# A change to a kernel

A Trainium2 kernel in raw Bass. Each change is traced through the code before it is run; then its result is given, and at the end why.

## The inputs

The reference program's inputs, by name, type and shape:

~~~text
L0_attn_x: float32 [2, 2048, 512]
L0_attn_q_w: float32 [512, 512]
L0_attn_k_w: float32 [32, 512]
L0_attn_v_w: float32 [32, 512]
L0_attn_o_w: float32 [512, 512]
L0_ffn_router_logits: float32 [512, 8]
L0_ffn_gating_einsum: float32 [8, 2, 512, 512]
L0_ffn_linear: float32 [8, 512, 512]
L0_ffn_per_expert_scale: float32 [8]
L0_ffn_router_scale: float32 [512]
L1_attn_W_in: float32 [512, 1536]
L1_attn_b_in: float32 [1536]
L1_attn_W_out: float32 [512, 512]
L1_attn_b_out: float32 [512]
L1_attn_gamma: float32 [512]
L1_attn_beta: float32 [512]
L1_ffn_gate_w: float32 [1408, 512]
L1_ffn_up_w: float32 [1408, 512]
L1_ffn_down_w: float32 [512, 1408]
L1_ffn_gate_s: float32 [1408]
L1_ffn_up_s: float32 [1408]
L1_ffn_down_s: float32 [512]
~~~

## The kernel

This version passes the check below. Parts that the changes do not touch are left out, as marked.

~~~python
from contextlib import ExitStack
import concourse.bass as bass
from concourse import mybir
F32 = mybir.dt.float32
F32R = mybir.dt.float32r
I32 = mybir.dt.int32
U32 = mybir.dt.uint32
ALU = mybir.AluOpType
ACT = mybir.ActivationFunctionType
AX = mybir.AxisListType
P = 128
B, S, D = 2, 2048, 512
T = B * S
NT = T // P
DC = D // P
E, H = 8, 512
# ... lines 17 to 20 left out
HEADS, HD = 16, 32
INTER = 1408
IC = INTER // P
# ... lines 24 to 28 left out
class Memory:
# ... lines 30 to 33 left out
    def sb(self, name, shape, dt=F32):
        return self.ctx.enter_context(self.nc.sbuf_tensor(f"{self.stage}_{name}", shape, dt))
    def ps(self, name, shape, dt=F32):
        return self.ctx.enter_context(self.nc.psum_tensor(f"{self.stage}_{name}_ps", shape, dt))
    def sem(self, name):
        handle = self.nc.alloc_semaphore(f"{self.stage}_{name}_sem")
        self.sems_held.append(handle)
# ... lines 41 to 64 left out
def setup_stage(nc, const):
    with ExitStack() as ctx:
        mem = Memory(nc, ctx, "setup")
        filled, picked = mem.sem("filled"), mem.sem("picked")
        block = ctx.enter_context(nc.Block())
        @block.gpsimd
        def _(pool):
            pool.memset(const["ident"][:], 0.0).then_inc(filled, 1)
            pool.memset(const["before"][:], 1.0).then_inc(filled, 1)
            pool.memset(const["ones"][:], 1.0).then_inc(filled, 1)
# ... lines 75 to 81 left out
def routing_stage(nc, stage, const, x, scale, logits_w, expert_scale, w_experts, box, yn, plan):
    with ExitStack() as ctx:
        mem = Memory(nc, ctx, stage)
# ... lines 85 to 132 left out
        whi_rdy, neg_rdy, wlo_in, next_in = mem.sem("whi_rdy"), mem.sem("neg_rdy"), mem.sems("wlo_in", 2), mem.sem("next_in")
# ... lines 134 to 140 left out
        block = ctx.enter_context(nc.Block())
        def piece(buf, n):
            return buf[:, n * WPIECE:(n + 1) * WPIECE]
        @block.sync
        def _(sp):
            def load(t, k):
                sp.dma_start(xb[:, k, :], x[bass.ds(t * P, P), :]).then_inc(x_in[k], 16)
            for t in range(NX):
                load(t, t)
                sp.sem_inc(y_st[t], 16)
            sp.dma_start(wl[:], logits_w).then_inc(w_in, 16)
            sp.dma_start(rs[:], scale).then_inc(w_in, 16)
# ... lines 153 to 159 left out
            for n in range(2 * WPIECES):
                arrived = raw_in[n] if n < WPIECES else next_in
                sp.dma_start(piece(box["lo"], n).bitcast(F32), w_experts[n // WPIECES, :, n % WPIECES, :]).then_inc(arrived, 16)
# ... lines 163 to 166 left out
        def _(pool):
# ... lines 168 to 193 left out
            for n in range(WPIECES):
                pool.wait_ge(neg_rdy, n + 1)
                pool.dma_start(piece(box["lo"], n).bitcast(F32), box["raw"][:, n % 2, :], accum_op=ALU.add).then_inc(wlo_in[n % 2], 16)
# ... lines 197 to 199 left out
        def _(act):
# ... lines 201 to 203 left out
            def step(t, k, i, last):
# ... lines 205 to 207 left out
                act.activation(yT[:, k % 2, :], tr[:, k % 2, :], ACT.Copy).then_inc(yT_rdy, 1)
                if not (isinstance(t, int) and t == 0):
                    keep(t - 1, (k - 1) % 2)
            def keep(t, k):
                act.wait_ge(lgT_rdy, t + 1)
                act.activation(lgT[0:E, bass.ds(t, 1), :], lgT_ps[k].unsqueeze(1), ACT.Copy).then_inc(lgT_kept, 1)
# ... lines 214 to 219 left out
            act.activation(small["egap"][:], small["gap"][:], ACT.Exp).then_inc(egap_rdy, 1)
            for n in range(WPIECES):
                act.wait_ge(raw_in[n], 16)
                act.activation(piece(box["hi"], n), piece(box["lo"], n).bitcast(F32), ACT.Copy).then_inc(whi_rdy, 1)
# ... lines 224 to 226 left out
                act.activation(box["raw"][:, n % 2, :], piece(box["hi"], n).bitcast(F32), ACT.Copy, scale=-1.0).then_inc(neg_rdy, 1)
        @block.tensor
        def _(pe):
            pe.sem_inc(yT_rdy, 4)
            pe.sem_inc(lgT_kept, 2)
            pe.wait_ge(wr_rdy, DC)
            def turn(t, k):
                pe.wait_ge(y_rdy, t + 1)
                pe.wait_ge(yT_rdy, t + 3)
                for c in range(DC):
                    ins = pe.transpose(tr[:, k % 2, c * P:(c + 1) * P], yb[:, k % NX, c * P:(c + 1) * P], const["ident"][:])
                ins.then_inc(tr_rdy, 1)
# ... lines 239 to 277 left out
        def _(dve):
# ... lines 279 to 298 left out
            def step(t, k, i, last):
# ... lines 300 to 305 left out
                dve.reciprocal(rstd[:, bass.ds(t, 1)], sd[:, bass.ds(t, 1)]).then_inc(rstd_rdy, 1)
# ... lines 307 to 355 left out
            dve.tensor_copy(plan["slot"][:].rearrange("p k t -> p (k t)"), slotf[:])
# ... lines 357 to 393 left out
def expert_stage(nc, stage, const, yn, ys, w_experts, box, plan):
    with ExitStack() as ctx:
        mem = Memory(nc, ctx, stage)
        w_hi, w_lo, raw = box["hi"], box["lo"], box["raw"]
        AHEAD = 4
# ... lines 399 to 409 left out
        at = mem.ps("at", [P, 2, H])
# ... lines 411 to 416 left out
        block = ctx.enter_context(nc.Block())
# ... lines 418 to 420 left out
        def _(pool):
# ... lines 422 to 433 left out
            def refill(j, e):
                with pool.If(e > 0):
# ... lines 436 to 439 left out
                    for n in range(WPIECES):
                        pool.wait_ge(raw_in[n % 2], read * (16 * WPIECES // 2) + 16 * (n // 2 + 1))
                        part = bass.ds(off + n * WPIECE, WPIECE)
                        pool.tensor_tensor(w_hi[:, part], raw[:, n % 2, :], const["ones"][:, 0:1].to_broadcast([P, WPIECE]), ALU.mult).then_inc(hi_w, 1)
# ... lines 444 to 450 left out
            pool.sem_inc(w_rdy, WPIECES)
# ... lines 452 to 455 left out
            for n in range(WPIECES):
                part = slice((WPIECES + n) * WPIECE, (WPIECES + n + 1) * WPIECE)
                raw_part = w_lo[:, part].bitcast(F32)
                pool.tensor_tensor(w_hi[:, part], raw_part, const["ones"][:, 0:1].to_broadcast([P, WPIECE]), ALU.mult).then_inc(hi_next, 1)
# ... lines 460 to 471 left out
        def _(sp):
            sp.sem_inc(st[0], 16)
            sp.sem_inc(st[1], 16)
# ... lines 475 to 481 left out
        def _(pe):
            warm(pe, const, tr[:, 0, 0:P], 10)
            used = pe.value_load(plan["used"][0:1, 0:1], min_val=FULL, max_val=NTL)
            def where_used(j, matmuls, done):
                if isinstance(j, int) and j >= FULL:
                    with pe.If(used > j):
                        matmuls()
                    with pe.Else():
                        pe.sem_inc(done, 1)
# ... lines 491 to 531 left out
            pe.sem_inc(xlo_rdy, 2)
            pe.sem_inc(alo_rdy, 2)
            pe.sem_inc(ac_rdy, 1)
            pe.sem_inc(dn_rdy, 2)
# ... lines 536 to 556 left out
        def _(act):
            def x_part(j, k):
                act.wait_ge(tr_rdy, j + 1)
                act.activation(x_hi[:, k, :], tr[:, k, :], ACT.Copy).then_inc(xhi_rdy, 1)
# ... lines 561 to 563 left out
            def a_part(j, k):
                act.wait_ge(at_rdy, j + 1)
                act.activation(a_hi[:, k, :], at[:, k, :], ACT.Copy).then_inc(ahi_rdy, 1)
            def out(j, k, i):
                act.wait_ge(dn_rdy, j + 3)
                act.wait_ge(st[k], 16 * (i + 1))
                act.activation(ob[:, k, :], dn[:, k, :], ACT.Copy).then_inc(ob_rdy, 1)
# ... lines 571 to 587 left out
        def _(dve):
# ... lines 589 to 594 left out
            def a_part(j, k):
                dve.wait_ge(ahi_rdy, j + 1)
                dve.tensor_tensor(a_lo[:, k, :], at[:, k, :], a_hi[:, k, :].bitcast(F32), ALU.subtract).then_inc(alo_rdy, 1)
# ... lines 598 to 610 left out
class Front:
    def __init__(self, mem, const, x, nx, ny, joined=None, x_new=None, ng=2):
        self.const, self.x, self.nx, self.ny, self.joined, self.x_to, self.ng = const, x, nx, ny, joined, x_new, ng
# ... lines 614 to 643 left out
    def gather(self, pool, begin=0, end=NT):
        ys, plan = self.joined
        for t in range(begin, end):
            if t >= self.ng:
                pool.wait_ge(self.x_rdy, t - self.ng + 1)
            for k in range(TOPK):
                pool.indirect_dma_start(
                    self.gb[:, t % self.ng, k, :], None, ys, bass.IndirectOffsetOnAxis(ap=plan["slot"][:, k, t:t + 1], axis=0),
# ... lines 652 to 670 left out
    def normalise(self, dve, t, k, i, ky, ahead):
# ... lines 672 to 678 left out
        dve.reciprocal(self.rstd[:, k % 2:k % 2 + 1], self.sd[:, k % 2:k % 2 + 1]).then_inc(self.rstd_rdy, 1)
# ... lines 680 to 687 left out
    def free(self, pe):
        pe.sem_inc(self.lo_rdy, 2)
    def turn(self, pe, t, k, ky):
        pe.wait_ge(self.y_rdy, t + 1)
        pe.wait_ge(self.lo_rdy, t + 1)
        for c in range(DC):
            ins = pe.transpose(self.tr[:, k % 2, c * P:(c + 1) * P], self.yb[:, ky, c * P:(c + 1) * P], self.const["ident"][:])
        ins.then_inc(self.tr_rdy, 1)
    def hi(self, act, t, k, to):
        act.wait_ge(self.tr_rdy, t + 1)
        act.activation(to, self.tr[:, k % 2, :].rearrange("p (c m) -> p c m", c=DC), ACT.Copy).then_inc(self.hi_rdy, 1)
# ... lines 699 to 706 left out
def projection_stage(nc, stage, const, x, x_new, joined, q_w, k_w, v_w, q_parts, kst, v, spare):
    with ExitStack() as ctx:
        mem = Memory(nc, ctx, stage)
        ys, plan = joined
        NQ = HEADS * HD
        NG, QC = NT // GA, NQ // P
        NX, NGB, NY, NQB = 8, 6, 2, 4
        AHEAD = GA
# ... lines 715 to 723 left out
        wkv_hi, wkv_lo = mem.sb("wkv_hi", [P, DC, 4 * HD], F32R), mem.sb("wkv_lo", [P, DC, 4 * HD], F32R)
        q_hi, q_lo = mem.sb("q_hi", [P, NQB, QW], F32R), mem.sb("q_lo", [P, NQB, QW], F32R)
        vT = mem.sb("vT", [HD, QW])
        tr = mem.ps("tr", [P, 2, D])
        q_ps = mem.ps("q", [P, 2, QW])
        kv_ps = mem.ps("kv", [P, QW])
        v_ps = mem.ps("v", [P, GA, HD])
# ... lines 731 to 735 left out
        block = ctx.enter_context(nc.Block())
# ... lines 737 to 739 left out
        def _(sp):
            def load(t):
                sp.dma_start(xb[:, t % NX, :], x[bass.ds(t * P, P), :]).then_inc(x_in[t % NX], 16)
            def keep(t):
                sp.wait_ge(sm["x_rdy"], t + 1)
                sp.dma_start(x_new[bass.ds(t * P, P), :], xb[:, t % NX, :]).then_inc(x_st[t % NX], 16)
# ... lines 746 to 749 left out
            def query(s):
                g, m, k = s // QC, s % QC, s % NQB
                sp.wait_ge(sm["qlo_rdy"], s + 1)
                for n, part in enumerate((q_hi, q_lo)):
# ... lines 754 to 756 left out
            for n in range(3):
                sp.dma_start(raw_kv[:, :, n * HD:(n + 1) * HD], k_w).then_inc(sm["kv_in"], 16)
            sp.dma_start(raw_kv[:, :, 3 * HD:], v_w).then_inc(sm["kv_in"], 16)
# ... lines 760 to 765 left out
            for t in range(AHEAD + 3):
                keep(t)
            for s in range(NT):
                if s + AHEAD + 3 < NT:
                    keep(s + AHEAD + 3)
# ... lines 771 to 781 left out
        def _(pool):
            def gather(t):
                if t >= NGB:
                    pool.wait_ge(sm["x_rdy"], t - NGB + 1)
                for k in range(TOPK):
                    pool.indirect_dma_start(
                        gb[:, t % NGB, k, :], None, ys, bass.IndirectOffsetOnAxis(ap=plan["slot"][:, k, t:t + 1], axis=0),
# ... lines 789 to 791 left out
            pool.memset(kst[96:98, :].bitcast(F32), 1.0).then_inc(sm["ones_rdy"], 1)
# ... lines 793 to 796 left out
        def _(pe):
            def turn(t):
                pe.wait_ge(sm["y_rdy"], t + 1)
                if t >= 2:
                    pe.wait_ge(sm["lo_rdy"], t - 1)
                for c in range(DC):
                    ins = pe.transpose(tr[:, t % 2, c * P:(c + 1) * P], yb[:, t % NY, c * P:(c + 1) * P], const["ident"][:])
                ins.then_inc(sm["tr_rdy"], 1)
            def keys_values(g):
# ... lines 806 to 812 left out
                for c in range(DC):
                    for n, (a, b) in enumerate(products((wkv_hi[:, c, :], wkv_lo[:, c, :]), (y_hi[:, g2, c, :], y_lo[:, g2, c, :]))):
                        ins = pe.matmul(kv_ps[:], a, b, start=(c == 0 and n == 0), stop=(c == DC - 1 and n == 2))
                ins.then_inc(sm["kv_rdy"], 1)
            def query(s):
# ... lines 818 to 820 left out
                for c in range(DC):
# ... lines 822 to 824 left out
                    for n, (a, b) in enumerate(products(wq, (y_hi[:, g2, c, :], y_lo[:, g2, c, :]))):
                        ins = pe.matmul(q_ps[:, s % 2, :], a, b, start=(c == 0 and n == 0), stop=(c == DC - 1 and n == 2))
                ins.then_inc(sm["q_rdy"], 1)
            def values(g):
# ... lines 829 to 831 left out
                for j in range(GA):
                    ins = pe.transpose(v_ps[:, j, :], vT[:, j * P:(j + 1) * P], const["ident"][0:HD, 0:HD])
                ins.then_inc(sm["v_rdy"], 1)
            for t in range(AHEAD):
                turn(t)
            keys_values(0)
            for s in range(NT):
                if s + AHEAD < NT:
                    turn(s + AHEAD)
# ... lines 841 to 846 left out
        def _(act):
# ... lines 848 to 852 left out
            def normalise(t):
# ... lines 854 to 856 left out
                act.activation(yb[:, t % NY, :], xb[:, t % NX, :], ACT.Identity, bias=shift[:, t % 2:t % 2 + 1], scale=rs[:, t % 2:t % 2 + 1]).then_inc(sm["y_rdy"], 1)
            def high(t):
# ... lines 859 to 861 left out
                act.activation(tile_of(y_hi, t), tr[:, t % 2, :].rearrange("p (c m) -> p c m", c=DC), ACT.Copy).then_inc(sm["hi_rdy"], 1)
            def weights_kv():
                act.wait_ge(sm["kv_in"], 64)
                act.activation(wkv_hi[:], raw_kv, ACT.Copy).then_inc(sm["kvhi_rdy"], 1)
            def weights_q(c):
                act.wait_ge(w_in[c], 16)
                act.activation(wq_hi[:, c, :], raw_q[:, c, :], ACT.Copy).then_inc(sm["qwhi_rdy"], 1)
            def keys_values(g):
                act.wait_ge(sm["kv_rdy"], g + 1)
                act.activation(kst[0:3 * HD, g * QW:(g + 1) * QW], kv_ps[0:3 * HD, :], ACT.Copy).then_inc(sm["khi_rdy"], 1)
                if g:
                    act.wait_ge(sm["v_rdy"], g)
                act.activation(vT[:], kv_ps[3 * HD:, :], ACT.Copy).then_inc(sm["vT_rdy"], 1)
            def values(g):
                act.wait_ge(sm["v_rdy"], g + 1)
                act.activation(v[:, g * GA:(g + 1) * GA, :], v_ps[:], ACT.Copy).then_inc(sm["v_kept"], 1)
            def query(s):
# ... lines 879 to 882 left out
                act.activation(q_hi[:, k, :], q_ps[:, s % 2, :], ACT.Copy).then_inc(sm["qhi_rdy"], 1)
# ... lines 884 to 919 left out
        def _(dve):
# ... lines 921 to 932 left out
            def scales(t):
# ... lines 934 to 937 left out
                dve.reciprocal(rs[:, k:k + 1], sd[:, k:k + 1]).then_inc(sm["rs_rdy"], 1)
# ... lines 939 to 949 left out
            def keys(g):
                dve.wait_ge(sm["khi_rdy"], g + 1)
                kl = kst[HD:2 * HD, g * QW:(g + 1) * QW]
                dve.tensor_tensor(kl, kv_ps[HD:2 * HD, :], kl.bitcast(F32), ALU.subtract).then_inc(sm["klo_rdy"], 1)
# ... lines 954 to 969 left out
            scales(3)
            weights_q(0)
            low(1)
            weights_q(1)
            low(2)
            weights_q(2)
            low(3)
            weights_q(3)
            front(4)
            front(5)
            scales(4)
            front(6)
            scales(5)
            for s in range(NT):
                if s + AHEAD + 3 < NT:
                    front(s + AHEAD + 3)
                if s + AHEAD + 2 < NT:
                    scales(s + AHEAD + 2)
                if s + AHEAD < NT:
                    low(s + AHEAD)
                if s % QC == 1:
                    keys(s // QC)
                if s:
                    query(s - 1)
            query(NT - 1)
QT = S // P
# ... lines 996 to 1002 stand in the diff
HPAIRS = PAIRS // 2
QUADS = (1, 3, 5)
LAG_QUAD = 3
# ... lines 1006 to 1012 stand in the diff
        mem = Memory(nc, ctx, stage)
        qst = mem.sb("qst", [P, 2, HEADS, P], F32R)
        pt = mem.sb("pt", [P, RING, HALF * P])
        pairs = mem.sb("pairs", [P, HPAIRS, HALF * P])
        mx = mem.sb("mx", [P, HEADS, KBLOCKS])
        neg = mem.sb("neg", [P, HALF])
        msplit = mem.sb("msplit", [P, 2, HALF], F32R)
# ... lines 1020 to 1035 stand in the diff
        BATCHES = N * UNITS // BATCH
        PIECES_ALL = 2 * N * UNITS
# ... lines 1038 to 1043 stand in the diff
                for lag in (LAG_QUAD, LAG_SUM):
                    half, j = divmod(p - lag, HPAIRS)
                    if 0 <= half < HALVES and (j in QUADS if lag == LAG_QUAD else j > QUADS[-1]):
                        due.append((half, j))
            return due
        def sums_until(half, j):
            return half * SUMS + (QUADS.index(j | 1) + 1 if j <= QUADS[-1] else len(QUADS) + j - QUADS[-1])
        @block.sync
        def _(sp):
            def load(x):
                n, h = divmod(x, 2)
                k = n % 2
                for r, part in enumerate((0, 0, 1)):
                    src = q_parts[part, h * HALF * HD:(h + 1) * HALF * HD, n * P:(n + 1) * P].rearrange("(h d) q -> d h q", d=HD)
                    sp.dma_start(qst[r * HD:(r + 1) * HD, k, h * HALF:(h + 1) * HALF, :].bitcast(F32), src).then_inc(q_in[k][h], 16)
            def maxima(x):
                n, h = divmod(x, 2)
                sp.wait_ge(mT_kept, x + 1)
                for part in range(2):
                    row = KROWS + part
                    sp.dma_start(qst[row:row + 1, n % 2, h * HALF:(h + 1) * HALF, :].bitcast(F32),
                                 mT[part * HALF:(part + 1) * HALF, :]).then_inc(m_in[h], 16)
            for x in range(4):
                load(x)
            for c in range(DC):
                sp.dma_start(raw[:, c, :], o_w[:, c, :]).then_inc(w_in, 16)
            maxima(0)
            for x in range(HALVES):
                if x + 1 < HALVES:
                    maxima(x + 1)
                if x + 4 < HALVES:
                    sp.wait_ge(s_rdy, HPIECES * (x + 1))
# ... lines 1076 to 1084 stand in the diff
                kt, g = divmod(r, 2)
                if r == 0:
                    pe.wait_ge(m_in[h], n * 32 + 32)
# ... lines 1088 to 1094 stand in the diff
                n, h = divmod(half, 2)
# ... lines 1096 to 1124 stand in the diff
                else:
# ... lines 1126 to 1157 stand in the diff
            act.sem_inc(pair_rdy, RING // 2)
# ... lines 1159 to 1164 stand in the diff
                if g == 0:
# ... lines 1166 to 1172 stand in the diff
                pool.wait_ge(whi_rdy, c + 1)
                pool.tensor_tensor(w_lo[:, c, :], raw[:, c, :], w_hi[:, c, :].bitcast(F32), ALU.subtract)
            for p in range(N * PAIRS):
# ... lines 1176 to 1182 stand in the diff
                    pool.dma_start(pairs[:, j - 1, :], pairs[:, j, :], accum_op=ALU.add).then_inc(quad_in[QUADS.index(j)], 16)
        @block.vector
        def _(dve):
            dve.sem_inc(mT_rdy, 1)
            def maxi(a):
                half, r = divmod(a, HPIECES)
# ... lines 1189 to 1198 stand in the diff
                dve.wait_ge(neg_rdy, 2 * half + 2)
                dve.tensor_tensor(msplit[:, 1, :], neg[:], msplit[:, 0, :].bitcast(F32), ALU.subtract).then_inc(ms_rdy, 1)
            def keep(half):
                n, h = divmod(half, 2)
# ... lines 1203 to 1249 stand in the diff
        NX = 4
        a_hi = mem.sb("a_hi", [P, 2, D], F32R)
        a_lo = mem.sb("a_lo", [P, 2, D], F32R)
        xb = mem.sb("xb", [P, NX, D])
        ob = mem.sb("ob", [P, 2, D])
        pr = mem.ps("pr", [P, 2, D])
        x_in, st = mem.sems("x_in", NX), mem.sems("st", 2)
        hi_rdy, lo_rdy, pr_rdy, ob_rdy = (mem.sem(n) for n in ("hi_rdy", "lo_rdy", "pr_rdy", "ob_rdy"))
        block = ctx.enter_context(nc.Block())
        def rows(t):
            return attn[:, bass.ds(t, 1)].rearrange("p a h m -> p a (h m)")
        @block.sync
        def _(sp):
            def load(t, k):
                sp.dma_start(xb[:, k, :], x[bass.ds(t * P, P), :]).then_inc(x_in[k], 16)
            for k in range(2):
                sp.sem_inc(st[k], 16)
            for t in range(NX):
                load(t, t)
            def step(t, k, i, last):
                sp.wait_ge(ob_rdy, t + 3)
                sp.dma_start(x_new[bass.ds(t * P, P), :], ob[:, k % 2, :]).then_inc(st[k % 2], 16)
                if not last:
                    load(t + NX, k)
            looped(sp, NT, NX, step)
            for k in range(2):
                sp.wait_ge(st[k], 16 * (NT // 2 + 1))
        @block.scalar
        def _(act):
            act.sem_inc(pr_rdy, 2)
            def step(t, k, i, last):
                act.wait_ge(pr_rdy, t + 1)
                act.activation(a_hi[:, k % 2, :].unsqueeze(1), rows(t), ACT.Copy).then_inc(hi_rdy, 1)
# ... lines 1283 to 1298 left out
        def _(pe):
            pe.sem_inc(ob_rdy, 2)
            def step(t, k, i, last):
                pe.wait_ge(lo_rdy, t + 1)
                pe.wait_ge(ob_rdy, t + 1)
                for c in range(DC):
                    cut = slice(c * P, (c + 1) * P)
                    for n, (a, b) in enumerate(products((a_hi[:, k % 2, cut], a_lo[:, k % 2, cut]), (w_hi[:, c, :], w_lo[:, c, :]))):
# ... lines 1307 to 1311 left out
def ffn_stage(nc, stage, const, x, x_new, joined, w_gate, w_up, w_down, gate_s, up_s, down_s, x_out):
    with ExitStack() as ctx:
        mem = Memory(nc, ctx, stage)
# ... lines 1315 to 1322 left out
        HALVES = -(-IC // 2)
        rb, ob = mem.sb("rb", [P, GF, D]), mem.sb("ob", [P, GF, D])
        gs, us, ds_ = mem.sb("gs", [P, IC]), mem.sb("us", [P, IC]), mem.sb("ds", [P, D])
        diff, total, flag = mem.sb("diff", [P, 3 * HALVES]), mem.sb("total", [P, 1]), mem.sb("flag", [1, 1], I32)
        gu = mem.ps("gu", [P, 2, 2, FW])
        dn = mem.ps("dn", [P, GF, D])
# ... lines 1329 to 1333 left out
        gu_rdy, sg_rdy, h_rdy, hhi_rdy, hlo_rdy, dn_rdy, o_half, o_rdy = (
            mem.sem(n) for n in ("gu_rdy", "sg_rdy", "h_rdy", "hhi_rdy", "hlo_rdy", "dn_rdy", "o_half", "o_rdy"))
        block = ctx.enter_context(nc.Block())
        NG = NT // GF
        res = x_new if joined else x
        AHEAD = 3
# ... lines 1340 to 1354 left out
        def _(sp):
# ... lines 1356 to 1376 left out
            for g in range(NG):
                for j in range(GF):
                    sp.wait_ge(o_rdy, g * GF + (j + 1))
# ... lines 1380 to 1384 left out
                for j in range(GF):
                    sp.wait_ge(o_rdy, g * GF + (j + 3))
# ... lines 1387 to 1409 left out
        def _(pe):
            f.free(pe)
            pe.sem_inc(h_rdy, 2)
            pe.sem_inc(o_rdy, 2)
            pe.sem_inc(hlo_rdy, 2)
            def turn(g):
                for j in range(GF):
                    f.turn(pe, g * GF + j, j, j)
            def passes(a, b, low):
                return [(x, y) for x, y, is_low in zip(*zip(*products(a, b)), (False, True, False)) if low or not is_low]
            def up(g, g2, m, low):
                k = (g2 * IC + m) % 2
                pe.wait_ge(h_rdy, g * IC + (m + 1))
                for q, (hi, lo) in enumerate(((wg_hi, wg_lo), (wu_hi, wu_lo))):
                    for c in range(DC):
                        ab = passes((y_hi[:, g2, c, :], y_lo[:, g2, c, :]), (hi[:, m, c * P:(c + 1) * P], lo[:, m, c * P:(c + 1) * P]), low)
                        for n, (y, w) in enumerate(ab):
                            ins = pe.matmul(gu[:, k, q, :], w, y, start=(c == 0 and n == 0), stop=(c == DC - 1 and n == len(ab) - 1))
                ins.then_inc(gu_rdy, 1)
            def compare():
                pe.wait_ge(diff_rdy, 2)
                pe.wait_ge(h_rdy, IC + 1)
                pe.matmul(gu[0:1, 1, 0, 0:1], const["ones"][:, 0:1], total[:], start=True, stop=True).then_inc(diff_rdy, 1)
            def down(g, j, low, first=False):
                pe.wait_ge(o_rdy, g * GF + (j + 1))
                for m in range(IC):
# ... lines 1436 to 1443 left out
                    for n, (a, b) in enumerate(ab):
                        ins = pe.matmul(dn[:, j, :], a, b, start=(m == 0 and n == 0), stop=(m == IC - 1 and n == len(ab) - 1))
                ins.then_inc(dn_rdy, 1)
            def step(g, g2, low):
# ... lines 1448 to 1450 left out
                if exists(g + 1):
                    turn(g + 1)
# ... lines 1453 to 1455 left out
            turn(0)
# ... lines 1457 to 1461 left out
            turn(1)
# ... lines 1463 to 1474 left out
        def _(act):
# ... lines 1476 to 1478 left out
            def high(m):
                act.wait_ge(gu_in[m], 32)
                act.activation(wu_hi[:, m, :], raw_u[:, m, :], ACT.Copy).then_inc(whi_u, 1)
# ... lines 1482 to 1491 left out
            def gate(g, m):
                k = (g * IC + m) % 2
                act.wait_ge(gu_rdy, g * IC + (m + 1))
                act.activation(sg[:, k, :], gu[:, k, 0, :], ACT.Silu, scale=gs[:, m:m + 1]).then_inc(sg_rdy, 1)
            def part(g, m):
                act.wait_ge(h_rdy, g * IC + (m + 3))
                act.activation(h_hi[:, m, :], hf[:, (g * IC + m) % 2, :], ACT.Copy).then_inc(hhi_rdy, 1)
# ... lines 1499 to 1525 left out
            for q in range(HALVES):
                if q == HALVES - 2:
# ... lines 1528 to 1545 left out
        def _(dve):
# ... lines 1547 to 1567 left out
            def output(g, j):
                dve.wait_ge(dn_rdy, g * GF + (j + 1))
                if g:
                    dve.wait_ge(st[j], 16 * g)
                dve.tensor_tensor(ob[:, j, :], dn[:, j, :], ds_[:], ALU.mult).then_inc(o_half, 1)
                dve.wait_ge(o_half, g * GF + (j + 1))
                dve.wait_ge(r_in[j], 16 * (g + 1))
                dve.tensor_tensor(ob[:, j, :], ob[:, j, :], rb[:, j, :], ALU.add).then_inc(o_rdy, 1)
# ... lines 1576 to 1618 left out
            dve.wait_ge(cmp_rdy, 3 * HALVES)
            dve.tensor_reduce(total[:], diff[:], AX.X, ALU.add).then_inc(diff_rdy, 1)
# ... lines 1621 to 1641 left out
def keyvalue_stage(nc, stage, const, x, w_kv, w_qT, w_out, b_kv, b_q, b_out, gamma, beta, beta_row, angles, x_out):
    with ExitStack() as ctx:
        mem = Memory(nc, ctx, stage)
# ... lines 1645 to 1672 left out
        asum, half, afac = mem.sb("asum", [P, DC]), mem.sb("half", [P, 1]), mem.sb("afac", [P, DC])
# ... lines 1674 to 1684 left out
        block = ctx.enter_context(nc.Block())
        SUMS_AT, PARTS_AT = NB, NB + 2
        LATE_PARTS = 2
        LEAD = 3
        @block.sync
        def _(sp):
# ... lines 1691 to 1704 left out
            for t in range(NT):
                if t + LEAD + 2 < NT:
                    sp.wait_ge(sm["y2_rdy"], t + LEAD + 1)
# ... lines 1708 to 1735 left out
        def _(pe):
            def turn(t):
                k = t % 2
                pe.wait_ge(sm["y2_rdy"], t + 1)
                if t >= 2:
                    pe.wait_ge(sm["yT_rdy"], t - 1)
                    pe.wait_ge(sm["tlo_rdy"], t - 1)
                for c in range(DC):
                    ins = pe.transpose(tr[:, k, c * P:(c + 1) * P], y2[:, k, c * P:(c + 1) * P], const["ident"][:])
                ins.then_inc(sm["tr_rdy"], 1)
# ... lines 1746 to 1770 left out
            def sums(b):
                pe.wait_ge(sm["acc_rdy"], (b + 1) * NB)
                if b:
                    pe.wait_ge(sm["a_kept"], b)
                for c in range(DC):
                    ins = pe.matmul(a_ps[:, c:c + 1], acc[:, b, c * P:(c + 1) * P], const["ones"][:, 0:1], start=True, stop=True)
                ins.then_inc(sm["a_rdy"], 1)
# ... lines 1778 to 1793 left out
            def out(t):
# ... lines 1795 to 1807 left out
                ins.then_inc(sm["o_rdy"], 1)
# ... lines 1809 to 1856 left out
        def _(act):
            def roots(t):
# ... lines 1859 to 1863 left out
                act.activation(sd[:, k, 1:2], mv[:, k, 1:2], ACT.Sqrt, bias=eps2[:], scale=1.0 + LN_EPS).then_inc(sm["sd_rdy"], 1)
            def normalise(t):
# ... lines 1866 to 1869 left out
                act.activation(y2[:, k, :], xb[:, k, :], ACT.Identity, bias=shift_x[:, t, 1:2], scale=rs[:, k, 1:2]).then_inc(sm["y2_rdy"], 1)
            def high(t):
# ... lines 1872 to 1875 left out
                act.activation(t_hi[:, k, :], tr[:, k, :], ACT.Copy).then_inc(sm["thi_rdy"], 1)
            def keep(t):
                act.activation(yT[:, t, :], tr[:, t % 2, :], ACT.Copy).then_inc(sm["yT_rdy"], 1)
            def weight(c):
                act.wait_ge(w_in[c], 16)
                act.activation(wk_hi[:, c, :], raw[:, 2 * c:2 * c + 2, :].rearrange("p h d -> p (h d)"), ACT.Copy, scale=gam[:, c:c + 1]).then_inc(sm["whi_rdy"], 1)
# ... lines 1882 to 1890 left out
            def mixed(b, m):
                act.wait_ge(sm["m_rdy"], b * DC + m + 1)
                act.activation(m_hi[b][:, m, :], m_ps[:], ACT.Copy, scale=gam[:, m:m + 1]).then_inc(sm["mhi_rdy"], 1)
            def high_again(t):
                if t < 2:
                    act.wait_ge(sm["kv_rdy"], NT - 1 + t)
                else:
                    act.wait_ge(sm["o_rdy"], t - 1)
                act.activation(t_hi[:, t % 2, :], yT[:, t, :], ACT.Copy).then_inc(sm["ohi_rdy"], 1)
# ... lines 1900 to 1929 left out
            def whole(t):
                act.wait_ge(xs_in[t % NX], 16 * (t // NX + 1))
                act.wait_ge(sm["scale_rdy"], t + 1)
                act.activation(xb[:, t % NX, :], xb[:, t % NX, :], ACT.Identity, bias=shift_x[:, t, 0:1], scale=scale_x[:, t:t + 1]).then_inc(sm["xy_rdy"], 1)
# ... lines 1934 to 1942 left out
        def _(dve):
# ... lines 1944 to 1952 left out
            def scales(t):
# ... lines 1954 to 1957 left out
                dve.reciprocal(rs[:, k, :], sd[:, k, :]).then_inc(sm["rs_rdy"], 1)
# ... lines 1959 to 1984 left out
            def gather(t):
                k, b = t % 2, t // NB
                dve.wait_ge(sm["nrm_rdy"], t + 1)
                dve.reciprocal(rn[:], nrm[:, k, :]).then_inc(sm["rn_rdy"], 1)
# ... lines 1989 to 1997 left out
            def shares(b):
                dve.wait_ge(sm["a_rdy"], b + 1)
                dve.tensor_copy(asum[:], a_ps[:]).then_inc(sm["a_kept"], 1)
                dve.wait_ge(sm["a_kept"], b + 1)
                dve.tensor_scalar(half[:], asum[:, 0:1], 0.25, 0.5, ALU.mult, ALU.add).then_inc(sm["half_rdy"], 1)
                dve.tensor_scalar(afac[:, 2:DC], asum[:, 2:DC], 0.5, 0.5, ALU.mult, ALU.add).then_inc(sm["af_rdy"], 1)
                dve.wait_ge(sm["half_rdy"], b + 1)
                dve.scalar_tensor_tensor(afac[:, 0:1], asum[:, 1:2], 0.25, half[:], ALU.mult, ALU.add).then_inc(sm["af_rdy"], 1)
                dve.scalar_tensor_tensor(afac[:, 1:2], asum[:, 1:2], -0.25, half[:], ALU.mult, ALU.add).then_inc(sm["af_rdy"], 1)
                dve.wait_ge(sm["af_rdy"], 3 * (b + 1))
                dve.wait_ge(sm["wo_in"], 48)
                if b:
                    dve.wait_ge(sm["b_rdy"], b)
                for c in range(DC):
                    dve.tensor_scalar(aw[:, c, :], wo[:, c, :], afac[:, c:c + 1], None, ALU.mult).then_inc(sm["aw_rdy"], 1)
            def query_bias(t):
# ... lines 2014 to 2019 left out
                elif 4 + DC <= t < 4 + 2 * DC:
                    c = t - 4 - DC
                    dve.wait_ge(sm["weighed_rdy"], DC)
                    dve.tensor_reduce(qb[:, c:c + 1], weighed[:, c, :], AX.X, ALU.add).then_inc(sm["qsum_rdy"], 1)
                elif t == 4 + 2 * DC:
# ... lines 2025 to 2027 left out
                    for c in range(DC):
                        dve.tensor_scalar(qb_w[:, c, :], const["ones"][:], qb[:, c:c + 1], None, ALU.mult).then_inc(sm["qbw_rdy"], 1)
# ... lines 2030 to 2042 left out
            for c in range(DC):
                dve.tensor_scalar(bet_w[:, c, :], const["ones"][:], bet[:, c:c + 1], None, ALU.mult).then_inc(sm["bet_rdy"], 1)
# ... lines 2045 to 2081 left out
            for t in range(NT):
                b, k, o = t // NB, t % 2, t % 4
                dve.wait_ge(sm["o_rdy"], t + 1)
# ... lines 2085 to 2101 left out
def build(nc, a, out):
    def scratch(name, shape):
        return nc.dram_tensor(name, shape, F32, kind="Internal").ap()
# ... lines 2105 to 2107 left out
    with ExitStack() as ctx:
        mem = Memory(nc, ctx, "all")
        const = {"ident": mem.sb("ident", [P, P]), "before": mem.sb("before", [P, P]), "ones": mem.sb("ones", [P, P]), "eps": mem.sb("eps", [P, 1])}
        plan = {"slot": mem.sb("slot", [P, TOPK, NT], U32), "weight": mem.sb("weight", [P, TOPK, NT])}
# ... lines 2112 to 2124 left out
        with ExitStack() as attended:
            outputs = Memory(nc, attended, "attended")
            attn = outputs.sb("attn", [P, NT, 2, 2 * P])
            ow_hi, ow_lo = outputs.sb("ow_hi", [P, DC, D], F32R), outputs.sb("ow_lo", [P, DC, D], F32R)
            with ExitStack() as attention:
                held = Memory(nc, attention, "attention")
                kst, v = held.sb("kst", [P, T], F32R), held.sb("v", [P, NT, HD])
# ... lines 2132 to 2176 left out
~~~

## The check

Each version is built for the chip and then run in the instruction-level simulator with its race detector on. The run must end, and the outputs must be finite and agree with the reference within bounds. A version can fail by a data race, a semaphore race, a deadlock, NaN or inf, wrong values, a read of memory that it has not written, or a refusal by the build. The simulator fills memory that was never written with NaN and refuses most reads of bytes that still belong to an earlier tile.

## Change 1, to the kernel above

~~~diff
--- before.py
+++ after.py
@@ -996,7 +996,7 @@
 HALF = HEADS // 2
 UNITS = 2 * QT
 BATCH = 4
-BANKS = 3
+SBANKS, MBANKS = 3, 4
 LEAD = 24
 RING = 8
 PAIRS = UNITS // 2
@@ -1006,7 +1006,6 @@
 LAG_SUM = 2
 KBLOCKS = S // (4 * P)
 PIECES = 4
-TURN_AT = 4
 KROWS = 3 * HD
 def attention_stage(nc, stage, const, q_parts, kst, v, attn, o_w, w_hi, w_lo):
     with ExitStack() as ctx:
@@ -1020,16 +1019,18 @@
         mT = mem.sb("mT", [2 * HALF, P])
         inv = mem.sb("inv", [P, 2 * P])
         raw = mem.sb("raw", [P, DC, D])
-        sc = mem.ps("sc", [P, BANKS, 4 * P])
-        am = mem.ps("am", [P, BANKS, 4 * P])
-        pv = mem.ps("pv", [P, 2, 2, 2 * P])
+        kept = mem.sb("kept", [P, 2, 2, 2 * P])
+        sc = mem.ps("sc", [P, SBANKS, 4 * P])
+        am = mem.ps("am", [P, MBANKS, 4 * P])
+        pv = mem.ps("pv", [P, 2, 2 * P])
         q_in = [mem.sems(f"q_in{k}_", 2) for k in range(2)]
         m_in = mem.sems("m_in", 2)
         quad_in = mem.sems("quad_in", len(QUADS))
         w_in, whi_rdy = mem.sem("w_in"), mem.sem("whi_rdy")
-        am_rdy, mx_rdy, neg_rdy, ms_rdy, mT_rdy, mT_kept, s_rdy, p_rdy, pv_rdy, pair_rdy, sum_rdy, inv_rdy, o_rdy = (
+        am_rdy, mx_rdy, neg_rdy, ms_rdy, mT_rdy, mT_kept, s_rdy, p_rdy, pv_rdy, pair_rdy, sum_rdy, inv_rdy, o_rdy, vals_kept, sums_kept = (
             mem.sem(n) for n in ("am_rdy", "mx_rdy", "neg_rdy", "ms_rdy", "mT_rdy", "mT_kept", "s_rdy",
-                                 "p_rdy", "pv_rdy", "pair_rdy", "sum_rdy", "inv_rdy", "o_rdy"))
+                                 "p_rdy", "pv_rdy", "pair_rdy", "sum_rdy", "inv_rdy", "o_rdy",
+                                 "vals_kept", "sums_kept"))
         block = ctx.enter_context(nc.Block())
         N = B * QT
         HALVES = 2 * N
@@ -1038,6 +1039,18 @@
         HPIECES = 2 * QT
         PER_HALF = QT // BATCH
         SUMS = len(QUADS) + HPAIRS - 1 - QUADS[-1]
+        AHEAD = 2 * BATCH + SBANKS
+        def turn_due(c, i):
+            half, at = divmod(c + 2, PER_HALF)
+            return half if at == 0 and i == 3 and 0 <= half < HALVES else None
+        am_use = []
+        for c in range(-LEAD // BATCH, BATCHES):
+            for i in range(2 * BATCH):
+                if 2 * (c * BATCH + LEAD) + i < PIECES_ALL:
+                    am_use.append(("max", 2 * (c * BATCH + LEAD) + i))
+                if turn_due(c, i) is not None:
+                    am_use.append(("turn", turn_due(c, i)))
+        am_slot = {use: k for k, use in enumerate(am_use)}
         def batch_sums(c):
             due = []
             for p in range(c * BATCH // 2, (c + 1) * BATCH // 2):
@@ -1076,9 +1089,13 @@
                     load(x + 4)
         @block.tensor
         def _(pe):
-            pe.sem_inc(mx_rdy, BANKS)
-            pe.sem_inc(p_rdy, BANKS)
-            pe.sem_inc(o_rdy, 2)
+            pe.sem_inc(p_rdy, SBANKS)
+            def am_bank(use):
+                k = am_slot[use]
+                if k >= MBANKS:
+                    kind, which = am_use[k - MBANKS]
+                    pe.wait_ge(mx_rdy if kind == "max" else mT_kept, which + 1)
+                return k % MBANKS
             def score(s):
                 half, r = divmod(s, HPIECES)
                 n, h = divmod(half, 2)
@@ -1088,7 +1105,7 @@
                 pe.wait_ge(p_rdy, s + 1)
                 hh = h * HALF + g * 4
                 o = (n // QT) * S + kt * P
-                pe.matmul(sc[:, s % BANKS, :], kst[0:KROWS + 2, o:o + P], qst[0:KROWS + 2, n % 2, hh:hh + 4, :],
+                pe.matmul(sc[:, s % SBANKS, :], kst[0:KROWS + 2, o:o + P], qst[0:KROWS + 2, n % 2, hh:hh + 4, :],
                           start=True, stop=True).then_inc(s_rdy, 1)
             def maxi(a):
                 half, r = divmod(a, HPIECES)
@@ -1096,29 +1113,24 @@
                 hd, block = divmod(r, KBLOCKS)
                 if r == 0:
                     pe.wait_ge(q_in[n % 2][h], (n // 2) * 48 + 48)
-                pe.wait_ge(mx_rdy, a + 1)
+                bank = am_bank(("max", a))
                 o = (n // QT) * S + block * 4 * P
-                pe.matmul(am[:, a % BANKS, :], qst[0:KROWS, n % 2, h * HALF + hd, :], kst[0:KROWS, o:o + 4 * P],
+                pe.matmul(am[:, bank, :], qst[0:KROWS, n % 2, h * HALF + hd, :], kst[0:KROWS, o:o + 4 * P],
                           start=True, stop=True).then_inc(am_rdy, 1)
             def turn(half):
-                h = half % 2
                 pe.wait_ge(ms_rdy, half + 1)
-                pe.wait_ge(o_rdy, half + 1)
-                pe.transpose(pv[0:2 * HALF, h, 0, 0:P], msplit[:].rearrange("p s h -> p (s h)").bitcast(F32),
+                bank = am_bank(("turn", half))
+                pe.transpose(am[0:2 * HALF, bank, 0:P], msplit[:].rearrange("p s h -> p (s h)").bitcast(F32),
                              const["ident"][:]).then_inc(mT_rdy, 1)
             def values(u):
                 half, kt = divmod(u, QT)
-                n, h = divmod(half, 2)
-                if kt == 0:
-                    pe.wait_ge(o_rdy, half + 1)
-                    pe.wait_ge(mT_kept, half + 1)
-                pe.wait_ge(p_rdy, BANKS + 2 * u + 2)
+                n = half // 2
+                pe.wait_ge(p_rdy, SBANKS + 2 * u + 2)
                 for j in range(4):
-                    ins = pe.matmul(pv[HD * j:HD * (j + 1), h, 0, :], v[:, (n // QT) * QT + kt, :], pt[:, u % RING, 2 * P * j:2 * P * (j + 1)],
+                    ins = pe.matmul(pv[HD * j:HD * (j + 1), 0, :], v[:, (n // QT) * QT + kt, :], pt[:, u % RING, 2 * P * j:2 * P * (j + 1)],
                                     start=(kt == 0), stop=(kt == QT - 1), skip_group_check=True)
                 ins.then_inc(pv_rdy, 1)
             def sums(half, j):
-                h = half % 2
                 if j in QUADS:
                     pe.wait_ge(quad_in[QUADS.index(j)], 16 * (half + 1))
                     slot = j - 1
@@ -1126,32 +1138,35 @@
                     pe.wait_ge(pair_rdy, RING // 2 + half * HPAIRS + j + 1)
                     slot = j
                 for i in range(4):
-                    ins = pe.matmul(pv[HD * i:HD * (i + 1), h, 1, :], const["ones"][:, 0:HD], pairs[:, slot, 2 * P * i:2 * P * (i + 1)],
+                    ins = pe.matmul(pv[HD * i:HD * (i + 1), 1, :], const["ones"][:, 0:HD], pairs[:, slot, 2 * P * i:2 * P * (i + 1)],
                                     start=False, stop=(j == HPAIRS - 1), skip_group_check=True)
                 ins.then_inc(sum_rdy, 1)
-            for a in range(2 * LEAD):
-                maxi(a)
-                if a == HPIECES + 2 * TURN_AT:
-                    turn(0)
-            for s in range(BANKS):
-                score(s)
-            for c in range(BATCHES):
+            for c in range(-LEAD // BATCH, BATCHES):
+                if c == 0:
+                    for s in range(SBANKS):
+                        score(s)
                 for i in range(2 * BATCH):
-                    a, s = 2 * (c * BATCH + LEAD) + i, 2 * c * BATCH + BANKS + i
+                    a, s = 2 * (c * BATCH + LEAD) + i, 2 * c * BATCH + SBANKS + i
                     if a < PIECES_ALL:
                         maxi(a)
-                    if s < PIECES_ALL:
+                    if turn_due(c, i) is not None:
+                        turn(turn_due(c, i))
+                    if c >= 0 and s < PIECES_ALL:
                         score(s)
-                    half, at = divmod(c + 2, PER_HALF)
-                    if at == 0 and i == 1 and half < HALVES:
-                        turn(half)
-                for half, j in batch_sums(c):
-                    sums(half, j)
+                if c < 0:
+                    continue
+                half, at = divmod(c, PER_HALF)
+                if at == 0 and half:
+                    pe.wait_ge(vals_kept, half)
+                if at == 1 and half:
+                    pe.wait_ge(sums_kept, half)
+                for done, j in batch_sums(c):
+                    sums(done, j)
                 for u in range(c * BATCH, (c + 1) * BATCH):
                     values(u)
-            for c in range(BATCHES, BATCHES + max(LAG_QUAD, LAG_SUM)):
-                for half, j in batch_sums(c):
-                    sums(half, j)
+            pe.wait_ge(vals_kept, HALVES)
+            for done, j in batch_sums(BATCHES):
+                sums(done, j)
         @block.scalar
         def _(act):
             act.sem_inc(pv_rdy, RING)
@@ -1159,6 +1174,17 @@
             act.wait_ge(w_in, 16 * DC)
             for c in range(DC):
                 act.activation(w_hi[:, c, :], raw[:, c, :], ACT.Copy).then_inc(whi_rdy, 1)
+            def keep_values(half):
+                if half >= 2:
+                    act.wait_ge(o_rdy, half - 1)
+                act.wait_ge(pv_rdy, RING + QT * (half + 1))
+                act.activation(kept[:, half % 2, 0, :], pv[:, 0, :], ACT.Copy).then_inc(vals_kept, 1)
+            def keep_sums(half):
+                if half >= 2:
+                    act.wait_ge(inv_rdy, PIECES * (half - 1))
+                act.wait_ge(sum_rdy, SUMS * (half + 1))
+                act.wait_ge(pv_rdy, RING + min(QT * (half + 1) + BATCH, N * UNITS))
+                act.activation(kept[:, half % 2, 1, :], pv[:, 1, :], ACT.Copy).then_inc(sums_kept, 1)
             for s in range(PIECES_ALL):
                 u, g = divmod(s, 2)
                 act.wait_ge(s_rdy, s + 1)
@@ -1166,7 +1192,15 @@
                     act.wait_ge(pv_rdy, u + 1)
                     if u % 2 == 0:
                         act.wait_ge(pair_rdy, u // 2 + 1)
-                act.activation(pt[:, u % RING, g * 4 * P:(g + 1) * 4 * P], sc[:, s % BANKS, :], ACT.Exp, scale=HD ** -0.5).then_inc(p_rdy, 1)
+                act.activation(pt[:, u % RING, g * 4 * P:(g + 1) * 4 * P], sc[:, s % SBANKS, :], ACT.Exp, scale=HD ** -0.5).then_inc(p_rdy, 1)
+                c, i = divmod(s + 1 - AHEAD, 2 * BATCH)
+                half, at = divmod(c, PER_HALF)
+                if i == 0 and at == PER_HALF - 1:
+                    keep_values(half)
+                if i == 0 and at == 0 and half > 0:
+                    keep_sums(half - 1)
+            keep_values(HALVES - 1)
+            keep_sums(HALVES - 1)
         @block.gpsimd
         def _(pool):
             for c in range(DC):
@@ -1176,7 +1210,7 @@
                 half, j = divmod(p, HPAIRS)
                 if half:
                     pool.wait_ge(sum_rdy, sums_until(half - 1, j))
-                pool.wait_ge(p_rdy, BANKS + 4 * p + 4)
+                pool.wait_ge(p_rdy, SBANKS + 4 * p + 4)
                 pool.tensor_tensor(pairs[:, j, :], pt[:, 2 * p % RING, :], pt[:, (2 * p + 1) % RING, :], ALU.add).then_inc(pair_rdy, 1)
                 if j in QUADS:
                     pool.wait_ge(pair_rdy, RING // 2 + p + 1)
@@ -1189,10 +1223,10 @@
                 hd, block = divmod(r, KBLOCKS)
                 hh = (half % 2) * HALF + hd
                 dve.wait_ge(am_rdy, a + 1)
-                dve.tensor_reduce(mx[:, hh, block:block + 1], am[:, a % BANKS, :], AX.X, ALU.max).then_inc(mx_rdy, 1)
+                dve.tensor_reduce(mx[:, hh, block:block + 1], am[:, am_slot["max", a] % MBANKS, :], AX.X, ALU.max).then_inc(mx_rdy, 1)
             def split(half):
                 h = half % 2
-                dve.wait_ge(mx_rdy, BANKS + HPIECES * (half + 1))
+                dve.wait_ge(mx_rdy, HPIECES * (half + 1))
                 dve.tensor_reduce(neg[:], mx[:, h * HALF:(h + 1) * HALF, :], AX.X, ALU.max, negate=True).then_inc(neg_rdy, 1)
                 dve.wait_ge(mT_rdy, half + 1)
                 dve.tensor_reduce(msplit[:, 0, :], mx[:, h * HALF:(h + 1) * HALF, :], AX.X, ALU.max, negate=True).then_inc(neg_rdy, 1)
@@ -1203,47 +1237,38 @@
                 dve.wait_ge(mT_rdy, half + 2)
                 if half:
                     dve.wait_ge(m_in[1 - h], n * 32 + (32 if h else 0))
-                dve.tensor_copy(mT[:], pv[0:2 * HALF, h, 0, 0:P]).then_inc(mT_kept, 1)
+                dve.tensor_copy(mT[:], am[0:2 * HALF, am_slot["turn", half] % MBANKS, 0:P]).then_inc(mT_kept, 1)
             def shares(half, piece):
                 if piece == 0:
-                    dve.wait_ge(sum_rdy, SUMS * (half + 1))
-                    dve.wait_ge(o_rdy, half + 2)
+                    dve.wait_ge(sums_kept, half + 1)
+                    if half:
+                        dve.wait_ge(o_rdy, half)
                 cut = slice(2 * P // PIECES * piece, 2 * P // PIECES * (piece + 1))
-                dve.reciprocal(inv[:, cut], pv[:, half % 2, 1, cut]).then_inc(inv_rdy, 1)
+                dve.reciprocal(inv[:, cut], kept[:, half % 2, 1, cut]).then_inc(inv_rdy, 1)
             def output(half):
                 n, h = divmod(half, 2)
                 dve.wait_ge(inv_rdy, PIECES * (half + 1))
-                dve.tensor_tensor(attn[:, n, h, :], pv[:, h, 0, :], inv[:], ALU.mult).then_inc(o_rdy, 1)
-            for a in range(2 * LEAD):
-                maxi(a)
-                if a == HPIECES - 1:
-                    split(0)
-                if a == HPIECES + 2 * TURN_AT:
-                    keep(0)
-            for c in range(BATCHES):
+                dve.wait_ge(vals_kept, half + 1)
+                dve.tensor_tensor(attn[:, n, h, :], kept[:, h, 0, :], inv[:], ALU.mult).then_inc(o_rdy, 1)
+            for c in range(-LEAD // BATCH, BATCHES):
                 for i in range(2 * BATCH):
                     a = 2 * (c * BATCH + LEAD) + i
                     if a < PIECES_ALL:
                         maxi(a)
-                    half, at = divmod(c + 2, PER_HALF)
-                    if at == 0 and i == 3 and half < HALVES:
-                        keep(half)
-                    half, at = divmod(c - PER_HALF, PER_HALF)
-                    if half < 0:
-                        continue
-                    if at == 0 and i == 2 * BATCH - 1:
-                        for piece in range(PIECES - 1):
-                            shares(half, piece)
-                    if at == 1 and i == 5:
-                        shares(half, PIECES - 1)
-                    if at == 1 and i == 2 * BATCH - 1:
+                    if turn_due(c, i) is not None:
+                        keep(turn_due(c, i))
+                half, at = divmod(c + 3, PER_HALF)
+                if at == 0 and 0 <= half < HALVES:
+                    split(half)
+                half, at = divmod(c - PER_HALF - 1, PER_HALF)
+                if half >= 0:
+                    shares(half, at)
+                    if at == PIECES - 1:
                         output(half)
-                half, at = divmod(c + 3, PER_HALF)
-                if at == 0 and half < HALVES:
-                    split(half)
-            for piece in range(PIECES):
-                shares(HALVES - 1, piece)
-            output(HALVES - 1)
+            for half in range((BATCHES - PER_HALF - 1) // PER_HALF, HALVES):
+                for piece in range(max(0, BATCHES - PER_HALF * (half + 1) - 1), PIECES):
+                    shares(half, piece)
+                output(half)
 def output_stage(nc, stage, const, attn, w_hi, w_lo, x, x_new):
     with ExitStack() as ctx:
         mem = Memory(nc, ctx, stage)
~~~

### Trace

1. The diff, hunk by hunk.
- `BANKS` becomes `SBANKS, MBANKS = 3, 4`; `TURN_AT` goes.
- New SBUF `kept`; `am` gets 4 banks; `pv` shrinks to `[P, 2, 2 * P]`; new semaphores `vals_kept`, `sums_kept`.
- New `AHEAD`, `turn_due`, `am_use`, `am_slot`.
- PE: presets of `mx_rdy` and `o_rdy` go; `am_bank` waits; `turn` writes `am`; `values` and `sums` write the single `pv`; new loop with waits on `vals_kept`, `sums_kept`.
- ACT: `keep_values`, `keep_sums` copy `pv` to `kept`.
- Pool: rename only.
- DVE: `maxi` and `keep` read `am` by slot; `shares` and `output` read `kept`; new loop.

2. Numbers. QT = 16, HALF = 8, UNITS = 32, PAIRS = 16, HPAIRS = 8, N = 32, HALVES = 64, BATCHES = 256, PIECES_ALL = 2048, HPIECES = 32, PER_HALF = 4, SUMS = 3 + 8 − 1 − 5 = 5, AHEAD = 11. PSUM: `sc` 3 banks, `am` 4, `pv` 512 fp32 = 1 bank, total 8. Values (columns 0-255) and sums (256-511) share that bank. `kept` adds 4 KiB per partition; the stage total cannot be formed from the printed lines.

3. `am` ring. PE and DVE both run c from −6, `maxi` then `turn`/`keep` at i == 3, the order of `am_use`. Use k waits for the reader of use k − 4: `mx_rdy >= which + 1` (no preset now) or `mT_kept >= which + 1`. `turn(0)` falls at c = −2, i = 3, after a = 35. `split(0)` runs on DVE at the end of c = −3, after a = 31, waiting `mx_rdy >= 32`. Readers wait `am_rdy` or `mT_rdy >= half + 2` (preset 1). Each bank has one engine at a time. The transpose writes fp32 to partitions 0-15, columns 0-127, which `keep` reads.

4. Schedule of sums. Batch c has p = 2c, 2c + 1; quads lag 3, j = 6, 7 lag 2. For half h: j = 1 at p = 8h + 4 (c = 4h + 2), j = 3 at c = 4h + 3, j = 5, 6, 7 at c = 4h + 4, ahead of that batch's `values`. `batch_sums(256)` gives j = 5, 6, 7 of half 63, so the shorter tail loses nothing.

5. Do the written-bits survive with `start=False` on every sum? The Trainium skill, PSUM — Partial Sum Buffer, states that a first matmul clears the bits of the whole bank on the quadrants it writes, not the data. `values` at kt = 0 (c = 4h) clears all four quadrants. Sum j = 1 at c = 4h + 2 finds clear bits and overwrites; later sums add. The next clearing comes after j = 7 in program order, and matmuls complete in that order. The sum data stays for `keep_sums`.

6. Position of the ACT copies. They follow the exp of s where s + 1 − 11 = 8c, so s = 8c + 10, the last score of PE batch c. `keep_values(h)` sits at c = 4h + 3 and `keep_sums(h)` at c = 4h + 4. Negative c: s = 2 gives s + 1 − 11 = −8, `divmod(-8, 8)` = (−1, 0). Then `divmod(-1, 4)` = (−1, 3), so `at == PER_HALF - 1` holds and nothing guards the half. `keep_values(-1)` is emitted after the exp of s = 2.

7. `keep_values(-1)`. `half >= 2` is false. The wait is `pv_rdy >= 8 + 16 * 0` = 8, met by the preset `act.sem_inc(pv_rdy, RING)`. The copy reads `pv[:, 0, :]` into `kept[:, 1, 0, :]` and increments `vals_kept` to 1. Has anything written `pv`? The first writer is `values(0)`, after PE's scores up to s = 10. Score 10 waits `p_rdy >= 11`, that is exp 7, and `values(0)` follows it. Exp 7 comes after the stray copy in ACT's in-order queue. So the copy is issued before any matmul has written `pv` in this stage. Those PSUM bytes are unwritten under this name or belong to a tensor of an earlier stage. The read happens on every schedule.

8. Does the stray read also race with the first write? `values(0)` waits `p_rdy >= 5` and stands behind score 10, which needs later ACT increments. That write is issued far later in any run, so the read of foreign bytes is met first.

9. Effect of the extra increment. `vals_kept` runs one ahead. At c = 4, `pe.wait_ge(vals_kept, 1)` is already met, so it does not wait for `keep_values(0)` (after exp 34). Is there other cover? Score 42 in batch 4 waits `p_rdy >= 43`, exp 39, which follows `keep_values(0)` in ACT's queue, so sums and values of batch 4 come after a later ACT increment; whether the detector accepts that as completion is open. `output(0)` waits `vals_kept >= 1`, also met early, but `shares(0, 0)` waits `sums_kept >= 1`, a later ACT copy. These weakened waits come long after step 7.

10. End of the ACT loop. `keep_values(63)` in the loop needs c = 255, s = 2050, beyond 2047, so the tail call is the only one. `keep_sums(62)` at c = 252 is s = 2026; `keep_sums(63)` is the tail. Total `vals_kept` = 65; `pe.wait_ge(vals_kept, 64)` is met after `keep_values(62)`. The final sums j = 5, 6, 7 can then write the `pv` bank while `keep_values(63)` reads it: a bank conflict, at the very end.

11. `keep_sums(h)` waits `sum_rdy >= 5(h + 1)` and `pv_rdy >= 8 + 16(h + 1) + 4`, the end of batch 4h + 4. PE next touches the bank at c = 4h + 5 after `sums_kept >= h + 1`. Reuse of `kept`: `o_rdy >= half - 1` means `output(half - 2)` done, `inv_rdy >= 4(half - 1)` means its shares done; both counts fit with no preset.

12. Deadlock? `keep_values(h)` needs values of batch 4h + 3, which need `p_rdy >= 3 + 2u + 2` with u = 16h + 15, exp 32h + 31, earlier on ACT. `shares(h, 0)` at the end of DVE batch 4h + 5 needs `keep_sums(h)`, which needs PE batch 4h + 4. `output(h)` comes at c = 4h + 8; `keep_values(h + 2)` at c = 4h + 11. DVE tail: (256 − 5) // 4 = 62, pieces from 256 − 252 − 1 = 3; the loop's last trip gave `shares(62, 2)`. No cycle appears.

13. Weighing. Three faults stem from the unguarded c = −1 trip. First and certain: ACT reads `pv[:, 0, :]` after exp 2, before any write to `pv`. Later: waits on `vals_kept` off by one, and the bank conflict at the end. The stray copy lands in `kept[:, 1, 0, :]`, overwritten by `keep_values(1)`, so NaN would not reach the output. The forecast is a refusal of that read as unwritten or foreign memory; should the simulator let it through, a race report follows.

Verdict before the run: it reads memory that it has not written, or goes out of bounds (chance of passing: 4 in 100).

### Result

The version read memory that it had not written, or went out of bounds.

~~~text
RuntimeError: Attempt to read data for psum tensor attend_pv_ps (id: 17) accessed memory that's potentially conflicting with
  - expert0_dn_ps (line 37, 
~~~

## Trying a fix

Steps 6 and 7 found it: `attend_pv_ps` is the `pv` that `keep_values(-1)` reads after exp 2, while its bytes still belong to `expert0_dn_ps`. The message is cut after "line 37". Guarding the half also restores the `vals_kept` counts of steps 9 and 10.

~~~diff
--- before.py
+++ after.py
@@ -1196,5 +1196,5 @@
                 c, i = divmod(s + 1 - AHEAD, 2 * BATCH)
                 half, at = divmod(c, PER_HALF)
-                if i == 0 and at == PER_HALF - 1:
+                if i == 0 and at == PER_HALF - 1 and half >= 0:
                     keep_values(half)
                 if i == 0 and at == 0 and half > 0:
~~~

With the guard, the first copy is `keep_values(0)` after exp 34, behind `pv_rdy >= 24`. `vals_kept` then ends at 64, so the final wait needs the tail copy, which depends on no final sum: no deadlock. No space is added. The remaining risk is `keep_sums` reading sums after the next half's first matmul has cleared their written-bits; bits and not data are cleared, so a pass is likely. Chance of passing: 86 in 100.

The patched version passed the check.

The run confirms the guard: the read is gone, and the check passed with `vals_kept` counted per half again. The patch cures the fault; it gives up no part of the change, and the patched version was not run on a chip. `keep_sums` already had `half > 0`. The forecast's risk, sums read after the next half's first matmul has cleared their bits, raised no failure here.

## Why change 1 failed

The rule comes from the check: most reads of bytes that still belong to an earlier tile are refused before they are written under the new name. Before the change, DVE alone read `pv`, behind semaphores that followed its writes, and `if half < 0: continue` kept the negative halves out.

On a chip the stray read alone is harmless, since `keep_values(1)` overwrites its result. The extra increment is not: `pe.wait_ge(vals_kept, HALVES)` passes after `keep_values(62)`, so the last sums can write the bank while `keep_values(63)` reads it. The Trainium skill, PSUM — Partial Sum Buffer, states that two engines on one bank and quadrant at once raise a collision error and give wrong reads (not run).

The trace in hindsight. Steps 6 and 7 decided it, by the real cause, and they hold. Step 7 rests on the preset of `pv_rdy`, an unchanged line in the diff; steps 7 and 12 also rest on that of `p_rdy`, which the diff rewrites, with the same count of 3, as `pe.sem_inc(p_rdy, SBANKS)`. Step 7 left open whether the bytes were unwritten or foreign; the message settles it as foreign. Whether the detector would accept the indirect cover in step 9 was not run.

To carry over. Where a trigger is computed by `divmod` of a loop index minus a lag, run the first trips, where the value is negative: the remainder can match the trigger with a negative quotient. Then check whether a semaphore preset lets that extra call through, and which waits its increment shifts by one.
